# A change to a kernel

A Trainium2 kernel in raw Bass. Each change is traced through the code before it is run; then its result is given, and at the end why.

## The inputs

From the reference program:

~~~python
kernel_name = 'mk_metaformer_d1_conv_nhwc128_r4_08de2f'
~~~

The reference program's inputs, by name, type and shape:

~~~text
x: float32 [16, 56, 56, 32]
L0_conv_w_qkv: float32 [32, 96]
L0_conv_b_qkv: float32 [96]
L0_conv_w_proj: float32 [32, 32]
L0_conv_b_proj: float32 [32]
L0_conv_rel_table: float32 [169, 4]
L0_ffn_router_w: float32 [32, 8]
L0_ffn_router_b: float32 [8]
L0_ffn_expert_w: float32 [8, 32, 32]
L0_ffn_expert_b: float32 [8, 32]
~~~

## The kernel

This version passes the check below. Parts that the changes do not touch are left out, as marked.

~~~python
from contextlib import ExitStack
import numpy as np
import concourse.bass as bass
from concourse import mybir
F32 = mybir.dt.float32
F32R = mybir.dt.float32r
BF16 = mybir.dt.bfloat16
ALU = mybir.AluOpType
ACT = mybir.ActivationFunctionType
AX = mybir.AxisListType.X
IMAGES, SIDE, C = 16, 56, 32
WS, SHIFT, HEADS = 7, 3, 4
D = C // HEADS
SCALE = float(D) ** -0.5
N = WS * WS
E = 8
UNITS = 16
ROWS = 2 * SIDE
A = 4
Q = 16
TOK = A * WS
COLS = Q * N
HALF = COLS // 2
EVEN = N + 1
PAD = 64
SLOT = 32
HN = HEADS * N
GROUPS = 4
LN1_EPS, LN2_EPS = 1e-6, 1e-5
BELOW_ALL = -3.0e38
ROW_CUTS = ((0, 48), (48, 53), (53, 56))
COL_CUTS = ((0, 25), (25, 28))
TRANSFERS = 2 * len(ROW_CUTS) * len(COL_CUTS)
PRE_FILLS = 12
TOKEN_FILLS = 5
WEIGHT_FILLS = 19
AHEAD = 6
MIX_PRODUCTS = (5, 9, 13, 16)
SHIFT_STEP = 2
TOP2_STEPS = 22
GAP_STEP = 11
NORM1 = ("load", "norm1_center", "norm1_square", "norm1_scale")
PRE_ORDER = ("keep", "xt", "xt", "prepare", "qk", "qk", "qk", "qk", "place", "v", "v", "ob", "ob", "obt", "obt")
LATE = ("replicate", "wt", "mix", "mix_drain", "final", "store")
SIDE_TASKS = {
    (0, 0): [("replicate", 0)], (0, 1): [("xt", 0)], (0, 2): [("xt", 1)], (1, 0): [("wt", 0), ("qk", 0)],
    (1, 1): [("y", 0)], (1, 2): [("y", 1)], (2, 0): [("qk", 1), ("back", 0)], (2, 2): [("back", 1)],
    (3, 0): [("qk", 2), ("keep", 0), ("load", 0)], (3, 1): [("norm2_center", 0), ("qk", 3)],
    (3, 2): [("mix", 0), ("place", 0)], (4, 0): [("mix", 1)], (4, 1): [("norm2_square", 0)],
    (4, 2): [("mix", 2), ("norm2_scale", 0)], (5, 0): [("mix", 3)], (5, 1): [("v", 0)], (5, 2): [("mix", 4)],
    (6, 0): [("mix", 5)], (6, 2): [("mix", 6)], (7, 0): [("x2t", 0), ("mix", 7)], (7, 1): [("x2t", 1)],
    (7, 2): [("mix", 8)], (8, 0): [("router", 0), ("mix", 9)], (8, 1): [("v", 1)],
    (8, 2): [("mix", 10), ("top2_pick", 0)], (9, 0): [("mix", 11)], (9, 1): [("top2_pick", 1)],
    (9, 2): [("mix", 12), ("mix_drain", 0)], (10, 0): [("top2_exp", 0), ("mix", 13)], (10, 1): [("ob", 0)],
    (10, 2): [("mix", 14), ("top2_weigh", 0)], (11, 0): [("mix", 15)], (11, 1): [("ob", 1), ("top2_weigh", 1)],
    (11, 2): [("mix", 16)], (12, 0): [("mix_drain", 1)], (12, 1): [("obt", 0), ("norm1_center", 0)],
    (12, 2): [("final", 0)], (13, 0): [("final", 1)], (13, 1): [("norm1_square", 0)],
    (13, 2): [("obt", 1), ("store", 0)], (14, 0): [("norm1_scale", 0)],
}
class Unit:
    def __init__(self, n, slab, par, number=None):
        self.n, self.slab, self.par = n, slab, par
        self.number = number
    def has_before(self, back):
        return self.number is None or self.number >= back
    def has_after(self):
        return self.number is None or self.number < UNITS - 1
    def after(self):
        return Unit(self.n + 1, None, None)
    def before(self, back):
        return Unit(self.n - back, None, None)
def fixed(n):
    return Unit(n, n // 2, n % 2, n)
def in_loop(it, offset):
    return Unit(it * 2 + offset, it + offset // 2, offset % 2)
def macro_step(older, post, att, ahead, next_unit):
    def side(place):
        for name, i in SIDE_TASKS.get(place, ()):
            unit = (next_unit if name in NORM1 else ahead if name in PRE_ORDER else
                    older if name in LATE else post)
            if unit is not None:
                yield name, unit, i
    for s in range(Q):
        yield "scores", att, s
        yield from side((s, 0))
        unit, q = (att, s + AHEAD) if s + AHEAD < Q else (ahead, s + AHEAD - Q)
        if unit is not None:
            yield "maximum", unit, q
            if q % 4 == 3:
                yield "split", unit, q // 4
        yield from side((s, 1))
        yield "pv", att, s
        if s % 4 == 0:
            unit = att if s else post
            if unit is not None:
                yield "normalise", unit, (s // 4 - 1) % GROUPS
        yield from side((s, 2))
        if s % 4 == 3:
            yield "pv_drain", att, s // 4
        if s % 4 == SHIFT_STEP:
            g = (s // 4 + 1) % GROUPS
            if g or ahead is not None:
                yield "shift", att if g else ahead, g
def program(eng):
    unit = [fixed(n) for n in range(UNITS)] + [None, None]
    for name in NORM1:
        yield name, unit[0], 0
    for k, name in enumerate(PRE_ORDER):
        yield name, unit[0], PRE_ORDER[:k].count(name)
        if name == "keep":
            yield "load", unit[1], 0
    for name in NORM1[1:]:
        yield name, unit[1], 0
    for q in range(AHEAD):
        yield "maximum", unit[0], q
        if q == 3:
            yield "split", unit[0], 0
    yield "shift", unit[0], 0
    yield from macro_step(None, None, *unit[0:3])
    yield from macro_step(None, *unit[0:4])
    yield from macro_step(*unit[0:5])
    yield from macro_step(*unit[1:6])
    with eng.Fori(0, (UNITS - 6) // 2) as it:
        near = [in_loop(it, 2 + k) for k in range(6)]
        yield from macro_step(*near[0:5])
        yield from macro_step(*near[1:6])
    yield from macro_step(*unit[UNITS - 4:UNITS + 1])
    yield from macro_step(*unit[UNITS - 3:UNITS + 2])
    tasks = [task for place in sorted(SIDE_TASKS) for task in SIDE_TASKS[place]]
    yield "normalise", unit[UNITS - 1], GROUPS - 1
    for name, i in tasks:
        if name not in NORM1 + PRE_ORDER:
            yield name, unit[UNITS - 2] if name in LATE else unit[UNITS - 1], i
    for name, i in tasks:
        if name in LATE:
            yield name, unit[UNITS - 1], i
def shape_constants():
    jj, ii = np.arange(N) // WS, np.arange(N) % WS
# ... lines 139 to 161 left out
    rank = np.tile(np.arange(E, 0, -1, dtype=np.float32), (128, 1))
# ... lines 163 to 167 left out
CONST_COLS = {"ident": 128, "z_sel": 128, "mask": 4 * PAD, "rank": E}
CONST_BF16_COLS = {"identb": 128, "first3": 128, "shift_sel": 4 * 2 * 128, "weight_sel": E * 128}
WEIGHT_COLS = {"wq": 128, "wk": 128, "biases": 4, "wv": 4 * C, "w_proj_o": 2 * C, "w_proj_b": 4 * 128,
               "wr": A * E, "rb": E, "bv_raw": C, "eb_raw": 128, "we": 2 * C}
def side_by_side(parts, cols):
    whole = np.zeros((128, sum(cols.values())), np.float32)
    c0 = 0
    for name, n in cols.items():
        flat = parts[name].reshape(parts[name].shape[0], n)
        whole[:flat.shape[0], c0:c0 + n] = flat
        c0 += n
    return whole
# ... lines 180 to 209 left out
def metaformer_block(nc, x, weights, rel_table, consts, consts_bf16, out):
    with ExitStack() as ctx:
        def sb(name, shape, dt=F32):
            return ctx.enter_context(nc.sbuf_tensor(name, shape, dt))
        def bank(name):
            return ctx.enter_context(nc.psum_tensor(name, [128, 512], F32))
# ... lines 216 to 226 left out
        rank = part["rank"][0:ROWS, :]
# ... lines 228 to 246 left out
        minus_half = sb("minus_half", [ROWS, TOK])
# ... lines 248 to 258 left out
        obt = [sb(f"obt{i}", [128, 2, 8, N]) for i in range(2)]
# ... lines 260 to 263 left out
        oe = [sb(f"oe{i}", [128, 4, 2, N]) for i in range(2)]
        rz = [sb(f"rz{i}", [128, 4, 2, N]) for i in range(2)]
        on = sb("on", [128, 2, Q, N])
# ... lines 267 to 271 left out
        logits, pick1, pick2 = (sb(n, [ROWS, TOK, E]) for n in ("logits", "pick1", "pick2"))
        tmp, mixw = sb("tmp", [ROWS, TOK, E]), sb("mixw", [ROWS, TOK, E])
        top = sb("top", [ROWS, 8, TOK])
        w_parts = sb("w_parts", [ROWS, WS, 3, A * E], BF16)
# ... lines 276 to 278 left out
        ps_max, ps_scores, ps_pv, ps_small = bank("ps_max"), bank("ps_scores"), bank("ps_pv"), bank("ps_small")
        ps_pre, ps_acc = bank("ps_pre"), bank("ps_acc")
        ps_token, ps_weight = bank("ps_token"), bank("ps_weight")
        per_unit = {
# ... lines 283 to 286 left out
            "rstd2": 1, "normed2": 1,
            "pre_filled": PRE_FILLS, "pre_drained": PRE_FILLS,
            "q_placed": 16 * A * HEADS, "k_placed": 16 * A,
            "max_filled": Q, "max_taken": Q, "shift_rounded": GROUPS, "shift_split": GROUPS,
            "shift_turned": GROUPS, "shift_rows_ready": GROUPS,
            "scores_filled": Q, "probs_ready": Q, "pv_done": Q, "pv_drained": GROUPS,
            "sums_spread": GROUPS, "sums_inverted": GROUPS, "o_normed": GROUPS,
            "projected": 2, "y_drained": 2, "sum_drained": 2,
            "token_filled": TOKEN_FILLS, "token_drained": TOKEN_FILLS,
            "weight_filled": WEIGHT_FILLS, "weight_drained": WEIGHT_FILLS,
            "top2_step": TOP2_STEPS, "gap_exp": 1, "x4_ready": 16 * 4 * A, "mixed": 4,
        }
        def sem(name):
            return ctx.enter_context(nc.semaphore(name))
# ... lines 301 to 333 left out
        sums_spread = sem("sums_spread")
        sums_inverted = sem("sums_inverted")
        o_normed = sem("o_normed")
# ... lines 337 to 341 left out
        weight_filled = sem("weight_filled")
# ... lines 343 to 356 left out
        weights_ready = sem("weights_ready")
        def upto(name, unit, i=None):
            k = per_unit[name]
            return unit.n * k + (k if i is None else i + 1)
        def over(s, n):
            return s.unsqueeze(2).to_broadcast([s.shape[0], s.shape[1], n])
        def pieces(dram, tile, unit):
# ... lines 364 to 371 left out
        def rel_loads():
            line = (2 * WS - 1) * HEADS
            for g in range(2):
                for mj in range(WS):
                    row = PAD * g + mj * WS
                    yield (rel_raw[row:row + WS, :, :, :].rearrange("p i j h -> p i (j h)"),
                           bass.AP(rel_table.tensor, rel_table.offset + mj * HEADS, [[line, WS], [line, WS], [1, WS * HEADS]]))
# ... lines 379 to 381 left out
        def _(sp):
            def load(v, _):
                if v.has_before(1):
                    sp.wait_ge(centered1, upto("centered1", v.before(1)))
                    sp.wait_ge(x_kept_ready, upto("x_kept_ready", v.before(1)))
                for tile, dram in pieces(x, xin, v):
                    sp.dma_start(tile, dram).then_inc(x_loaded, 16)
            def keep(v, _):
                sp.wait_ge(x_loaded, upto("x_loaded", v))
                if v.has_before(2):
                    sp.wait_ge(token_drained, upto("token_drained", v.before(2), 1))
                sp.dma_start(x_kept[v.par].rearrange("p j k c -> p (j k c)"),
                             xin.rearrange("p j k c -> p (j k c)")).then_inc(x_kept_ready, 16)
# ... lines 395 to 410 left out
            def replicate(w, _):
                sp.wait_ge(token_drained, upto("token_drained", w, 3))
                if w.has_before(1):
                    sp.wait_ge(mixed, upto("mixed", w.before(1)))
                for a in range(A):
                    for e in range(4):
                        sp.dma_start(x4[C * e:C * e + C, a, :], x2t[C * a:C * a + C, :]).then_inc(x4_ready, 16)
            def store(w, _):
                sp.wait_ge(weight_drained, upto("weight_drained", w))
                for tile, dram in pieces(out, x2[w.par], w):
                    sp.dma_start(dram, tile).then_inc(out_stored, 16)
            for step, unit, i in program(sp):
# ... lines 423 to 430 left out
                elif step == "store":
                    store(unit, i)
            sp.wait_ge(out_stored, UNITS * per_unit["out_stored"])
        @block.gpsimd
        def _(pool):
            def norm1_center(v, _):
                pool.wait_ge(mean1, upto("mean1", v))
                if v.has_before(1):
                    pool.wait_ge(pre_filled, upto("pre_filled", v.before(1), 1))
                nc.gpsimd.tensor_tensor(
                    xc1[:, :, :, :], xin.rearrange("p j k c -> p k j c"),
                    st1[:, 1, :].rearrange("p (j k) -> p k j", j=A).unsqueeze(3).to_broadcast([ROWS, WS, A, C]),
                    ALU.add).then_inc(centered1, 1)
            def norm1_scale(v, _):
                pool.wait_ge(var1, upto("var1", v))
                nc.gpsimd.tensor_tensor(st1[:, 4, :], st1[:, 3, :], minus_half[:, :], ALU.pow).then_inc(rstd1, 1)
                pool.wait_ge(rstd1, upto("rstd1", v))
                pool.wait_ge(squared1, upto("squared1", v))
                xc = xc1[:, :, :, :].rearrange("p k j c -> p (k j) c")
                nc.gpsimd.tensor_tensor(xc, xc, over(st1[:, 4, :], C), ALU.mult).then_inc(normed1, 1)
            def norm2_center(w, _):
                pool.wait_ge(mean2, upto("mean2", w))
                if w.has_before(1):
                    pool.wait_ge(token_filled, upto("token_filled", w.before(1), 3))
                nc.gpsimd.tensor_tensor(
                    xc2[:, :, :, :], x2[w.par].rearrange("p j k c -> p k j c"),
                    st2[:, 1, :].rearrange("p (j k) -> p k j", j=A).unsqueeze(3).to_broadcast([ROWS, WS, A, C]),
                    ALU.add).then_inc(centered2, 1)
            def norm2_scale(w, _):
                pool.wait_ge(var2, upto("var2", w))
                nc.gpsimd.tensor_tensor(st2[:, 4, :], st2[:, 3, :], minus_half[:, :], ALU.pow).then_inc(rstd2, 1)
                pool.wait_ge(rstd2, upto("rstd2", w))
                pool.wait_ge(squared2, upto("squared2", w))
                xc = xc2[:, :, :, :].rearrange("p k j c -> p (k j) c")
                nc.gpsimd.tensor_tensor(xc, xc, over(st2[:, 4, :], C), ALU.mult).then_inc(normed2, 1)
            def normalise(u, g):
                pool.wait_ge(sums_inverted, upto("sums_inverted", u, g))
                pool.wait_ge(pv_drained, upto("pv_drained", u, g))
                if g == 0:
                    if u.has_before(1):
                        pool.wait_ge(projected, upto("projected", u.before(1), 1))
                nc.gpsimd.tensor_tensor(
                    on[:, :, 4 * g:4 * g + 4, :], oe[g % 2].rearrange("p q s n -> p s q n"),
                    rz[g % 2].rearrange("p q s n -> p s q n"), ALU.mult).then_inc(o_normed, 1)
            nc.gpsimd.memset(minus_half[:, :], -0.5)
            nc.gpsimd.memset(qbd[0][:, :, :, :], 0.0)
            nc.gpsimd.memset(kz[0][:, :, :, :], 0.0).then_inc(zeroed_even, 1)
            for step, unit, i in program(pool):
                if step == "norm1_center":
                    norm1_center(unit, i)
                elif step == "norm1_scale":
                    norm1_scale(unit, i)
                elif step == "norm2_center":
                    norm2_center(unit, i)
                elif step == "norm2_scale":
                    norm2_scale(unit, i)
                elif step == "normalise":
                    normalise(unit, i)
                elif step == "place" and unit.number == 0:
                    nc.gpsimd.memset(qbd[1][:, :, :, :], 0.0)
                    nc.gpsimd.memset(kz[1][:, :, :, :], 0.0)
                    nc.gpsimd.memset(mr[1][:, :], 0.0).then_inc(zeroed_odd, 1)
        @block.scalar
        def _(act):
            def norm1_square(v, _):
                if v.has_before(3):
                    act.wait_ge(sqsum2, upto("sqsum2", v.before(3)))
# ... lines 498 to 502 left out
            def norm2_square(w, _):
                if w.number is None or w.number + 2 < UNITS:
                    act.wait_ge(sqsum1, upto("sqsum1", Unit(w.n + 2, None, None)))
                else:
                    act.wait_ge(sqsum2, upto("sqsum2", w.before(1)))
                act.wait_ge(centered2, upto("centered2", w))
                nc.scalar.activation(sq[:, :, :, :], xc2[:, :, :, :], ACT.Square).then_inc(squared2, 1)
# ... lines 510 to 560 left out
            def shift_drain(u, g):
# ... lines 562 to 567 left out
                if u.number == 0 and g == 1:
                    act.wait_ge(zeroed_odd, 1)
                nc.scalar.copy(mr[g % 2][0:32, :], ps_small[0:32, 0:HN // 2].bitcast(BF16)).then_inc(shift_rows_ready, 1)
            def exponentials(u, q):
                act.wait_ge(scores_filled, upto("scores_filled", u, q))
# ... lines 573 to 576 left out
                        act.wait_ge(pv_done, upto("pv_done", u.before(1), q + Q - 2))
                nc.scalar.activation(pt[q % 2][:, :, :, :].rearrange("p s h n -> p (s h n)"),
                                          ps_scores[:, 0:2 * HN], ACT.Exp).then_inc(probs_ready, 1)
            def pv_drain(u, g):
                act.wait_ge(pv_done, upto("pv_done", u, 4 * g + 3))
                if g >= 2:
                    act.wait_ge(o_normed, upto("o_normed", u, g - 2))
                else:
                    if u.has_before(1):
                        act.wait_ge(o_normed, upto("o_normed", u.before(1), g + 2))
                nc.scalar.copy(oe[g % 2][:, :, :, :].rearrange("p q s n -> p (q s n)"), ps_pv[:, 0:HALF]).then_inc(pv_drained, 1)
            def y_drain(w, b):
                act.wait_ge(projected, upto("projected", w, b))
                if b == 0:
                    if w.has_before(2):
                        act.wait_ge(weight_filled, upto("weight_filled", w.before(2)))
                    elif w.has_before(1):
                        act.wait_ge(token_filled, upto("token_filled", w.before(1), 1))
                nc.scalar.activation(
                    ym[:, :, SIDE * b:SIDE * b + SIDE].rearrange("p k (i j) -> p i k j", j=WS),
                    ps_acc[:, 0:HALF].rearrange("p (i k j) -> p i k j", k=WS, j=WS), ACT.Identity,
                    bias=biases[:, 2:3]).then_inc(y_drained, 1)
            def x2t_drain(w, i):
# ... lines 600 to 604 left out
                nc.scalar.copy(x2t[:, c0:c1], ps_token[:, 0:c1 - c0]).then_inc(token_drained, 1)
            def top2_exp(w, _):
                act.wait_ge(top2_step, upto("top2_step", w, GAP_STEP))
                nc.scalar.activation(top[:, 3, :], top[:, 2, :], ACT.Exp).then_inc(gap_exp, 1)
            def wt_drain(w, _):
                act.wait_ge(weight_filled, upto("weight_filled", w, 0))
                nc.scalar.copy(wt[:, :], ps_weight[0:96, 0:COLS // 2].bitcast(BF16)).then_inc(weight_drained, 1)
            def mix_drain(w, half):
                act.wait_ge(mixed, upto("mixed", w, 2 * half + 1))
                if half == 0:
                    if w.has_after():
                        act.wait_ge(token_filled, upto("token_filled", w.after(), 1))
                    else:
                        act.wait_ge(weight_filled, upto("weight_filled", w.before(1)))
                nc.scalar.copy(ym[:, :, :].rearrange("p k r -> p (k r)")[:, HALF * half:HALF * half + HALF],
                                    ps_acc[:, 0:HALF]).then_inc(sum_drained, 1)
            act.dma_start(const_tile[:, :], consts).then_inc(consts_loaded, 16)
            act.dma_start(weight_tile[:, :], weights).then_inc(weights_loaded, 16)
# ... lines 623 to 660 left out
        def _(dve):
            def norm1_center(v, _):
                dve.wait_ge(x_loaded, upto("x_loaded", v))
                if v.has_before(1):
                    dve.wait_ge(centered1, upto("centered1", v.before(1)))
                nc.vector.tensor_reduce(st1[:, 0, :], xin.rearrange("p j k c -> p (j k) c"), AX, ALU.add).then_inc(sum1, 1)
                dve.wait_ge(sum1, upto("sum1", v))
                nc.vector.tensor_scalar(st1[:, 1, :], st1[:, 0, :], -1.0 / C, None, ALU.mult).then_inc(mean1, 1)
            def norm1_scale(v, _):
                dve.wait_ge(squared1, upto("squared1", v))
                if v.has_before(1):
                    dve.wait_ge(normed1, upto("normed1", v.before(1)))
                nc.vector.tensor_reduce(st1[:, 2, :], sq[:, :, :, :].rearrange("p k j c -> p (k j) c"), AX, ALU.add).then_inc(sqsum1, 1)
                dve.wait_ge(sqsum1, upto("sqsum1", v))
                nc.vector.tensor_scalar(st1[:, 3, :], st1[:, 2, :], 1.0 / C, LN1_EPS, ALU.mult, ALU.add).then_inc(var1, 1)
            def norm2_center(w, _):
                dve.wait_ge(token_drained, upto("token_drained", w, 1))
                if w.has_before(1):
                    dve.wait_ge(centered2, upto("centered2", w.before(1)))
                nc.vector.tensor_reduce(st2[:, 0, :], x2[w.par].rearrange("p j k c -> p (j k) c"), AX, ALU.add).then_inc(sum2, 1)
                dve.wait_ge(sum2, upto("sum2", w))
                nc.vector.tensor_scalar(st2[:, 1, :], st2[:, 0, :], -1.0 / C, None, ALU.mult).then_inc(mean2, 1)
            def norm2_scale(w, _):
                dve.wait_ge(squared2, upto("squared2", w))
                if w.has_before(1):
                    dve.wait_ge(normed2, upto("normed2", w.before(1)))
                nc.vector.tensor_reduce(st2[:, 2, :], sq[:, :, :, :].rearrange("p k j c -> p (k j) c"), AX, ALU.add).then_inc(sqsum2, 1)
                dve.wait_ge(sqsum2, upto("sqsum2", w))
                nc.vector.tensor_scalar(st2[:, 3, :], st2[:, 2, :], 1.0 / C, LN2_EPS, ALU.mult, ALU.add).then_inc(var2, 1)
            def maximum(u, q):
                dve.wait_ge(max_filled, upto("max_filled", u, q))
                nc.vector.tensor_reduce(
                    mx[(q // 4) % 2][:, :, q % 4, :],
                    ps_max[0:2 * N, 0:2 * A * EVEN].rearrange("p (s a m) -> p s a m", s=2, a=A)[:, :, :, 0:N], AX, ALU.max).then_inc(max_taken, 1)
            def split(u, g):
                m = mx[g % 2].rearrange("p s q a -> p s (q a)")
                hi, lo = ms[g % 2][:, :, 0, :], ms[g % 2][:, :, 1, :]
                dve.wait_ge(max_taken, upto("max_taken", u, 4 * g + 3))
                if g >= 2:
                    dve.wait_ge(shift_turned, upto("shift_turned", u, g - 2))
                else:
                    if u.has_before(1):
                        dve.wait_ge(shift_turned, upto("shift_turned", u.before(1), g + 2))
                nc.vector.tensor_scalar(hi, m, -1.0, None, ALU.mult).then_inc(shift_rounded, 1)
                dve.wait_ge(shift_rounded, upto("shift_rounded", u, g))
                nc.vector.scalar_tensor_tensor(out=lo, in0=m, scalar=-1.0, in1=hi, op0=ALU.mult,
                                                    op1=ALU.subtract).then_inc(shift_split, 1)
            def normalise(u, g):
                dve.wait_ge(sums_spread, upto("sums_spread", u, g))
                if g >= 2:
                    dve.wait_ge(o_normed, upto("o_normed", u, g - 2))
                else:
                    if u.has_before(1):
                        dve.wait_ge(o_normed, upto("o_normed", u.before(1), g + 2))
                nc.vector.reciprocal(rz[g % 2][:, :, :, :].rearrange("p q s n -> p (q s n)"),
                                          ps_small[:, 0:HALF]).then_inc(sums_inverted, 1)
            def residual(w, i):
                dve.wait_ge(token_filled, upto("token_filled", w, i))
                dve.wait_ge(x_kept_ready, upto("x_kept_ready", w))
                k0, k1 = (0, 4) if i == 0 else (4, 7)
                if i == 0:
                    if w.has_before(2):
                        dve.wait_ge(out_stored, upto("out_stored", w.before(2)))
                nc.vector.tensor_tensor(
                    x2[w.par][:, :, k0:k1, :].rearrange("p j k c -> p k j c"),
                    ps_token[0:ROWS, 0:(k1 - k0) * 128].rearrange("p (k j c) -> p k j c", j=A, c=C),
                    x_kept[w.par][:, :, k0:k1, :].rearrange("p j k c -> p k j c"), ALU.add).then_inc(token_drained, 1)
            def router(w, _):
                dve.wait_ge(token_filled, upto("token_filled", w, 4))
                nc.vector.tensor_tensor(
                    logits[:, :, :], ps_token[0:ROWS, 0:TOK * E].rearrange("p (t e) -> p t e", e=E),
                    rb[:, :].unsqueeze(1).to_broadcast([ROWS, TOK, E]), ALU.add).then_inc(token_drained, 1)
            at = [0]
            def link(ins, w):
                ins.then_inc(top2_step, 1)
                dve.wait_ge(top2_step, upto("top2_step", w, at[0]))
                at[0] += 1
            def largest(w, vals, m, r, pick):
                tt, V = nc.vector.tensor_tensor, nc.vector
                link(V.tensor_reduce(top[:, m, :], vals, AX, ALU.max), w)
                link(tt(tmp[:, :, :], vals, over(top[:, m, :], E), ALU.is_equal), w)
                link(tt(tmp[:, :, :], tmp[:, :, :], rank[:, :].unsqueeze(1).to_broadcast([ROWS, TOK, E]), ALU.mult), w)
                link(V.tensor_reduce(top[:, r, :], tmp[:, :, :], AX, ALU.max), w)
                link(tt(pick, tmp[:, :, :], over(top[:, r, :], E), ALU.is_equal), w)
            def top2_pick(w, i):
                if i == 0:
                    at[0] = 0
                    dve.wait_ge(token_drained, upto("token_drained", w, 4))
                    largest(w, logits[:, :, :], 0, 7, pick1[:, :, :])
                else:
                    link(nc.vector.scalar_tensor_tensor(out=logits[:, :, :], in0=pick1[:, :, :], scalar=BELOW_ALL,
                                                        in1=logits[:, :, :], op0=ALU.mult, op1=ALU.add), w)
                    largest(w, logits[:, :, :], 1, 6, pick2[:, :, :])
                    if w.has_before(1):
                        dve.wait_ge(gap_exp, upto("gap_exp", w.before(1)))
                    assert at[0] == GAP_STEP
                    link(nc.vector.tensor_tensor(top[:, 2, :], top[:, 1, :], top[:, 0, :], ALU.subtract), w)
            def top2_weigh(w, i):
                tt, V = nc.vector.tensor_tensor, nc.vector
                if i == 0:
                    dve.wait_ge(gap_exp, upto("gap_exp", w))
                    link(V.tensor_scalar(top[:, 4, :], top[:, 3, :], 1.0, None, ALU.add), w)
                    link(V.reciprocal(top[:, 5, :], top[:, 4, :]), w)
                    link(tt(top[:, 4, :], top[:, 3, :], top[:, 5, :], ALU.mult), w)
                    link(tt(pick1[:, :, :], pick1[:, :, :], over(top[:, 5, :], E), ALU.mult), w)
                    link(tt(pick2[:, :, :], pick2[:, :, :], over(top[:, 4, :], E), ALU.mult), w)
                    link(tt(mixw[:, :, :], pick1[:, :, :], pick2[:, :, :], ALU.add), w)
                    return
                parts = [w_parts[:, :, k, :] for k in range(3)]
                whole = mixw[:, :, :].rearrange("p (k j) e -> p k (j e)", j=A)
                rest = tmp[:, :, :].rearrange("p (k j) e -> p k (j e)", j=A)
                if w.has_before(1):
                    dve.wait_ge(weight_filled, upto("weight_filled", w.before(1), 0))
                link(V.tensor_copy(parts[0], whole), w)
                link(tt(rest, whole, parts[0], ALU.subtract), w)
                link(V.tensor_copy(parts[1], rest), w)
                link(tt(parts[2], rest, parts[1], ALU.subtract), w)
                assert at[0] == TOP2_STEPS, at[0]
            def mix(w, i):
                if i == 16:
                    return
                half, eh, a = i // E, i // A % 2, i % A
                dve.wait_ge(weight_filled, upto("weight_filled", w, 1 + i))
                if i == 0:
                    dve.wait_ge(x4_ready, upto("x4_ready", w))
                if eh == 0 and half:
                    dve.wait_ge(mixed, upto("mixed", w, 0))
                elif eh == 0:
                    if w.has_before(1):
                        dve.wait_ge(mixed, upto("mixed", w.before(1), 2))
                tokens = x4[:, a, HALF * half:HALF * half + HALF]
                nc.vector.tensor_tensor(tokens if eh else zt[:, a, :], ps_weight[:, 0:HALF], tokens,
                                        ALU.mult).then_inc(weight_drained, 1)
            def final(w, i):
                dve.wait_ge(weight_filled, upto("weight_filled", w, 17 + i))
                k0, k1 = (0, 4) if i == 0 else (4, 7)
                tokens = x2[w.par][:, :, k0:k1, :].rearrange("p j k c -> p k j c")
                nc.vector.tensor_tensor(
                    tokens, ps_weight[0:ROWS, 0:(k1 - k0) * 128].rearrange("p (k j c) -> p k j c", j=A, c=C),
                    tokens, ALU.add).then_inc(weight_drained, 1)
            V = nc.vector
            def ones(buf):
                for g in range(2):
                    ins = V.memset(buf[PAD * g:PAD * g + N, :, :, :, 16 + D * g:16 + D * g + D].rearrange(
                        "p q s h t -> p (q s h) t"), 1.0)
                return ins
            count = [0]
            def chain(ins):
                ins.then_inc(weight_step, 1)
                count[0] += 1
                dve.wait_ge(weight_step, count[0])
# ... lines 812 to 845 left out
            for step, unit, i in program(dve):
# ... lines 847 to 858 left out
                    dve.wait_ge(odd_v_zeroed, 1)
                    ones(vb[1]).then_inc(odd_v_zeroed, 1)
                elif step == "maximum":
                    maximum(unit, i)
                elif step == "split":
                    split(unit, i)
                elif step == "normalise":
                    normalise(unit, i)
                elif step == "back":
                    residual(unit, i)
                elif step == "router":
                    router(unit, i)
                elif step == "top2_pick":
                    top2_pick(unit, i)
                elif step == "top2_weigh":
                    top2_weigh(unit, i)
                elif step == "mix":
                    mix(unit, i)
                elif step == "final":
                    final(unit, i)
        @block.tensor
        def _(pe):
# ... lines 881 to 889 left out
            def qk(v, i):
                pe.wait_ge(pre_drained, upto("pre_drained", v, 1 + i))
                b = i % 2
                mm(ps_pre[:, 0:HALF], (wq if i < 2 else wk)[:, :],
                        xt[:, 8 * b:8 * b + 8, :, :].rearrange("p q k i -> p (q k i)"), start=True, stop=True).then_inc(pre_filled, 1)
            def v_products(v, i):
# ... lines 896 to 904 left out
                ins.then_inc(pre_filled, 1)
            def ob(v, i):
                pe.wait_ge(pre_drained, upto("pre_drained", v, 7 + i))
                for hh in range(2):
# ... lines 909 to 933 left out
                             qbd[u.par][:, q, 2 * s:2 * s + 2, :].rearrange("p h n -> p (h n)").bitcast(F32R),
                             kz[u.par][:, q, :, 0:EVEN].bitcast(F32R), start=True, stop=True)
                ins.then_inc(max_filled, 1)
            def shift_turn(u, g):
                pe.wait_ge(shift_split, upto("shift_split", u, g))
                if g >= 2:
                    pe.wait_ge(sums_inverted, upto("sums_inverted", u, g - 2))
                else:
                    if u.has_before(1):
                        pe.wait_ge(sums_inverted, upto("sums_inverted", u.before(1), g + 2))
                if g or u.has_before(1):
                    pe.wait_ge(shift_rows_ready, upto("shift_rows_ready", u, g - 1))
                for s in range(2):
                    ins = nc.tensor.transpose(
                        ps_small[0:32, :].bitcast(BF16)[:, 2 * N * s:2 * N * s + 2 * N],
                        ms[g % 2][:, s, :, :].rearrange("p k r -> p (k r)"), identb[0:2 * N, 0:2 * N])
                ins.then_inc(shift_turned, 1)
# ... lines 951 to 972 left out
            def normalise(u, g):
                pe.wait_ge(pv_drained, upto("pv_drained", u, g))
                if g < GROUPS - 1:
                    pe.wait_ge(shift_rows_ready, upto("shift_rows_ready", u, g + 1))
                elif u.number != UNITS - 1:
                    pe.wait_ge(shift_rows_ready, upto("shift_rows_ready", u.after(), 0))
                if g or u.has_before(1):
                    pe.wait_ge(sums_inverted, upto("sums_inverted", u, g - 1))
                mm(ps_small[:, 0:HALF], z_sel[:, :], oe[g % 2][:, :, :, :].rearrange("p q s n -> p (q s n)"),
                        start=True, stop=True).then_inc(sums_spread, 1)
            def y(w, b):
                if b:
                    pe.wait_ge(y_drained, upto("y_drained", w, 0))
                elif w.has_before(2):
                    pe.wait_ge(sum_drained, upto("sum_drained", w.before(2)))
                elif w.has_before(1):
                    pe.wait_ge(y_drained, upto("y_drained", w.before(1)))
                for hh in range(2):
                    mm(ps_acc[:, 0:HALF], w_proj_b[:, b, hh, :, :].rearrange("p a c -> p (a c)"),
                       obt[w.par][:, hh, :, :].rearrange("p i n -> p (i n)"), start=(hh == 0), stop=False,
                       skip_group_check=True)
                if b == 0:
                    pe.wait_ge(o_normed, upto("o_normed", w))
                for p in range(2):
                    ins = mm(ps_acc[64 * p:64 * p + 64, 0:HALF], w_proj_o[:, :, :].rearrange("p g c -> p (g c)"),
                             on[:, p, 8 * b:8 * b + 8, :].rearrange("p q n -> p (q n)"), start=False, stop=True,
                             skip_group_check=True)
                ins.then_inc(projected, 1)
            def turn_back(bank, i):
                for k in range(*((0, 4) if i == 0 else (4, 7))):
                    ins = nc.tensor.transpose(bank[0:ROWS, (k % 4) * 128:(k % 4) * 128 + 128], ym[:, k, :],
                                              ident[:, :])
                return ins
            def back(w, i):
                pe.wait_ge(y_drained, upto("y_drained", w))
                if i or w.has_before(1):
                    pe.wait_ge(token_drained, upto("token_drained", w, i - 1))
                turn_back(ps_token, i).then_inc(token_filled, 1)
# ... lines 1011 to 1017 left out
            def router(w, _):
                pe.wait_ge(token_drained, upto("token_drained", w, 3))
                for k in range(WS):
                    ins = mm(ps_token[0:ROWS, 32 * k:32 * k + 32], x2t[:, ROWS * k:ROWS * k + ROWS],
                             wr[:, :, :].rearrange("p a e -> p (a e)"), start=True, stop=True)
                ins.then_inc(token_filled, 1)
            def wt_turn(w, _):
# ... lines 1025 to 1027 left out
                for k in range(WS):
                    ins = nc.tensor.transpose(ps_weight[0:96, :].bitcast(BF16)[:, ROWS * k:ROWS * k + ROWS],
                                              w_parts[:, k, :, :].rearrange("p t e -> p (t e)"),
                                              identb[0:ROWS, 0:ROWS])
                ins.then_inc(weight_filled, 1)
            def mix(w, i):
                if i < 16:
                    half, eh, a = i // E, i // A % 2, i % A
                    pe.wait_ge(weight_drained, upto("weight_drained", w, i))
                    mm(ps_weight[:, 0:HALF], weight_sel[:, eh, a, :], wt[:, HALF * half:HALF * half + HALF],
                            start=True, stop=True).then_inc(weight_filled, 1)
                if i not in MIX_PRODUCTS:
                    return
                half, eh = divmod(MIX_PRODUCTS.index(i), 2)
                if eh == 0:
                    if half:
                        pe.wait_ge(sum_drained, upto("sum_drained", w, 0))
                    elif w.has_after():
                        pe.wait_ge(y_drained, upto("y_drained", w.after()))
                    else:
                        pe.wait_ge(sum_drained, upto("sum_drained", w.before(1)))
                    for k in range(3):
                        mm(ps_acc[:, 0:HALF], eb[:, k, :], wt[:, HALF * half:HALF * half + HALF],
                           start=(k == 0), stop=False, skip_group_check=True)
                pe.wait_ge(weight_drained, upto("weight_drained", w, E * half + A * eh + A))
                for a in range(A):
                    tokens = x4[:, a, HALF * half:HALF * half + HALF] if eh else zt[:, a, :]
                    ins = mm(ps_acc[C * a:C * a + C, 0:HALF], we[:, eh, :], tokens, start=False, stop=(eh == 1),
                             skip_group_check=True)
                ins.then_inc(mixed, 1)
            def final(w, i):
                pe.wait_ge(sum_drained, upto("sum_drained", w))
                pe.wait_ge(weight_drained, upto("weight_drained", w, 16 + i))
                turn_back(ps_weight, i).then_inc(weight_filled, 1)
            pe.wait_ge(consts_loaded, 16)
            for step, unit, i in program(pe):
# ... lines 1064 to 1099 left out
def kernel(x, L0_conv_w_qkv, L0_conv_b_qkv, L0_conv_w_proj, L0_conv_b_proj, L0_conv_rel_table,
# ... lines 1101 to 1115 left out
    args = [nc.dram_tensor(name, a.shape, mybir.dt.from_np(a.dtype), kind="ExternalInput").ap()
            for name, a in arrays.items()]
    args.append(nc.dram_tensor("out", (IMAGES, SIDE, SIDE, C), F32, kind="ExternalOutput").ap())
# ... lines 1119 to 1121 left out
~~~

## The check

Each version is built for the chip and then run in the instruction-level simulator with its race detector on. The run must end, and the outputs must be finite and agree with the reference within bounds. A version can fail by a data race, a semaphore race, a deadlock, NaN or inf, wrong values, a read of memory that it has not written, or a refusal by the build. The simulator fills memory that was never written with NaN and refuses most reads of bytes that still belong to an earlier tile.

## Change 1, to the kernel above

~~~diff
--- before.py
+++ after.py
@@ -38,7 +38,7 @@
 MIX_PRODUCTS = (5, 9, 13, 16)
 SHIFT_STEP = 2
 TOP2_STEPS = 22
-GAP_STEP = 11
+GAP_STEP = 9
 NORM1 = ("load", "norm1_center", "norm1_square", "norm1_scale")
 PRE_ORDER = ("keep", "xt", "xt", "prepare", "qk", "qk", "qk", "qk", "place", "v", "v", "ob", "ob", "obt", "obt")
 LATE = ("replicate", "wt", "mix", "mix_drain", "final", "store")
@@ -50,11 +50,11 @@
     (4, 2): [("mix", 2), ("norm2_scale", 0)], (5, 0): [("mix", 3)], (5, 1): [("v", 0)], (5, 2): [("mix", 4)],
     (6, 0): [("mix", 5)], (6, 2): [("mix", 6)], (7, 0): [("x2t", 0), ("mix", 7)], (7, 1): [("x2t", 1)],
     (7, 2): [("mix", 8)], (8, 0): [("router", 0), ("mix", 9)], (8, 1): [("v", 1)],
-    (8, 2): [("mix", 10), ("top2_pick", 0)], (9, 0): [("mix", 11)], (9, 1): [("top2_pick", 1)],
-    (9, 2): [("mix", 12), ("mix_drain", 0)], (10, 0): [("top2_exp", 0), ("mix", 13)], (10, 1): [("ob", 0)],
-    (10, 2): [("mix", 14), ("top2_weigh", 0)], (11, 0): [("mix", 15)], (11, 1): [("ob", 1), ("top2_weigh", 1)],
-    (11, 2): [("mix", 16)], (12, 0): [("mix_drain", 1)], (12, 1): [("obt", 0), ("norm1_center", 0)],
-    (12, 2): [("final", 0)], (13, 0): [("final", 1)], (13, 1): [("norm1_square", 0)],
+    (8, 2): [("mix", 10), ("top2", 0)], (9, 0): [("mix", 11)], (9, 1): [("top2", 1)],
+    (9, 2): [("mix", 12), ("mix_drain", 0)], (10, 0): [("top2", 2), ("mix", 13)], (10, 1): [("top2", 3), ("ob", 0)],
+    (10, 2): [("mix", 14), ("top2_exp", 0)], (11, 0): [("mix", 15), ("top2", 4)], (11, 1): [("ob", 1), ("top2", 5)],
+    (11, 2): [("mix", 16)], (12, 0): [("mix_drain", 1), ("top2", 6)], (12, 1): [("obt", 0), ("norm1_center", 0)],
+    (12, 2): [("final", 0), ("top2", 7)], (13, 0): [("final", 1)], (13, 1): [("norm1_square", 0)],
     (13, 2): [("obt", 1), ("store", 0)], (14, 0): [("norm1_scale", 0)],
 }
 class Unit:
@@ -88,12 +88,17 @@
             yield "maximum", unit, q
             if q % 4 == 3:
                 yield "split", unit, q // 4
+        if s % 4 == 1:
+            unit = att if s > 1 else post
+            if unit is not None:
+                yield "invert", unit, 2 * ((s // 4 - 1) % GROUPS) + 1
         yield from side((s, 1))
         yield "pv", att, s
         if s % 4 == 0:
             unit = att if s else post
             if unit is not None:
                 yield "normalise", unit, (s // 4 - 1) % GROUPS
+                yield "invert", unit, 2 * ((s // 4 - 1) % GROUPS)
         yield from side((s, 2))
         if s % 4 == 3:
             yield "pv_drain", att, s // 4
@@ -128,6 +133,8 @@
     yield from macro_step(*unit[UNITS - 3:UNITS + 2])
     tasks = [task for place in sorted(SIDE_TASKS) for task in SIDE_TASKS[place]]
     yield "normalise", unit[UNITS - 1], GROUPS - 1
+    yield "invert", unit[UNITS - 1], 2 * GROUPS - 2
+    yield "invert", unit[UNITS - 1], 2 * GROUPS - 1
     for name, i in tasks:
         if name not in NORM1 + PRE_ORDER:
             yield name, unit[UNITS - 2] if name in LATE else unit[UNITS - 1], i
@@ -290,7 +297,7 @@
             "max_filled": Q, "max_taken": Q, "shift_rounded": GROUPS, "shift_split": GROUPS,
             "shift_turned": GROUPS, "shift_rows_ready": GROUPS,
             "scores_filled": Q, "probs_ready": Q, "pv_done": Q, "pv_drained": GROUPS,
-            "sums_spread": GROUPS, "sums_inverted": GROUPS, "o_normed": GROUPS,
+            "sums_spread": GROUPS, "sums_inverted": 2 * GROUPS, "o_normed": 2 * GROUPS,
             "projected": 2, "y_drained": 2, "sum_drained": 2,
             "token_filled": TOKEN_FILLS, "token_drained": TOKEN_FILLS,
             "weight_filled": WEIGHT_FILLS, "weight_drained": WEIGHT_FILLS,
@@ -463,16 +470,17 @@
                 pool.wait_ge(squared2, upto("squared2", w))
                 xc = xc2[:, :, :, :].rearrange("p k j c -> p (k j) c")
                 nc.gpsimd.tensor_tensor(xc, xc, over(st2[:, 4, :], C), ALU.mult).then_inc(normed2, 1)
-            def normalise(u, g):
-                pool.wait_ge(sums_inverted, upto("sums_inverted", u, g))
+            def invert(u, i):
+                g, half = divmod(i, 2)
+                quads = slice(2 * half, 2 * half + 2)
+                pool.wait_ge(sums_inverted, upto("sums_inverted", u, i))
                 pool.wait_ge(pv_drained, upto("pv_drained", u, g))
-                if g == 0:
+                if i == 0:
                     if u.has_before(1):
                         pool.wait_ge(projected, upto("projected", u.before(1), 1))
                 nc.gpsimd.tensor_tensor(
-                    on[:, :, 4 * g:4 * g + 4, :], oe[g % 2].rearrange("p q s n -> p s q n"),
-                    rz[g % 2].rearrange("p q s n -> p s q n"), ALU.mult).then_inc(o_normed, 1)
-            nc.gpsimd.memset(minus_half[:, :], -0.5)
+                    on[:, :, 4 * g + 2 * half:4 * g + 2 * half + 2, :], oe[g % 2][:, quads, :, :].rearrange("p q s n -> p s q n"),
+                    rz[g % 2][:, quads, :, :].rearrange("p q s n -> p s q n"), ALU.mult).then_inc(o_normed, 1)
             nc.gpsimd.memset(qbd[0][:, :, :, :], 0.0)
             nc.gpsimd.memset(kz[0][:, :, :, :], 0.0).then_inc(zeroed_even, 1)
             for step, unit, i in program(pool):
@@ -484,8 +492,8 @@
                     norm2_center(unit, i)
                 elif step == "norm2_scale":
                     norm2_scale(unit, i)
-                elif step == "normalise":
-                    normalise(unit, i)
+                elif step == "invert":
+                    invert(unit, i)
                 elif step == "place" and unit.number == 0:
                     nc.gpsimd.memset(qbd[1][:, :, :, :], 0.0)
                     nc.gpsimd.memset(kz[1][:, :, :, :], 0.0)
@@ -580,10 +588,10 @@
             def pv_drain(u, g):
                 act.wait_ge(pv_done, upto("pv_done", u, 4 * g + 3))
                 if g >= 2:
-                    act.wait_ge(o_normed, upto("o_normed", u, g - 2))
+                    act.wait_ge(o_normed, upto("o_normed", u, 2 * (g - 2) + 1))
                 else:
                     if u.has_before(1):
-                        act.wait_ge(o_normed, upto("o_normed", u.before(1), g + 2))
+                        act.wait_ge(o_normed, upto("o_normed", u.before(1), 2 * (g + 2) + 1))
                 nc.scalar.copy(oe[g % 2][:, :, :, :].rearrange("p q s n -> p (q s n)"), ps_pv[:, 0:HALF]).then_inc(pv_drained, 1)
             def y_drain(w, b):
                 act.wait_ge(projected, upto("projected", w, b))
@@ -705,15 +713,17 @@
                 dve.wait_ge(shift_rounded, upto("shift_rounded", u, g))
                 nc.vector.scalar_tensor_tensor(out=lo, in0=m, scalar=-1.0, in1=hi, op0=ALU.mult,
                                                     op1=ALU.subtract).then_inc(shift_split, 1)
-            def normalise(u, g):
+            def invert(u, i):
+                g, half = divmod(i, 2)
                 dve.wait_ge(sums_spread, upto("sums_spread", u, g))
-                if g >= 2:
-                    dve.wait_ge(o_normed, upto("o_normed", u, g - 2))
-                else:
-                    if u.has_before(1):
-                        dve.wait_ge(o_normed, upto("o_normed", u.before(1), g + 2))
-                nc.vector.reciprocal(rz[g % 2][:, :, :, :].rearrange("p q s n -> p (q s n)"),
-                                          ps_small[:, 0:HALF]).then_inc(sums_inverted, 1)
+                if half == 0:
+                    if g >= 2:
+                        dve.wait_ge(o_normed, upto("o_normed", u, 2 * (g - 2) + 1))
+                    else:
+                        if u.has_before(1):
+                            dve.wait_ge(o_normed, upto("o_normed", u.before(1), 2 * (g + 2) + 1))
+                nc.vector.reciprocal(rz[g % 2][:, 2 * half:2 * half + 2, :, :].rearrange("p q s n -> p (q s n)"),
+                                     ps_small[:, HALF // 2 * half:HALF // 2 * half + HALF // 2]).then_inc(sums_inverted, 1)
             def residual(w, i):
                 dve.wait_ge(token_filled, upto("token_filled", w, i))
                 dve.wait_ge(x_kept_ready, upto("x_kept_ready", w))
@@ -735,47 +745,54 @@
                 ins.then_inc(top2_step, 1)
                 dve.wait_ge(top2_step, upto("top2_step", w, at[0]))
                 at[0] += 1
-            def largest(w, vals, m, r, pick):
+            def at_largest(w, vals, m):
+                link(nc.vector.tensor_reduce(top[:, m, :], vals, AX, ALU.max), w)
+                link(nc.vector.tensor_tensor(tmp[:, :, :], vals, over(top[:, m, :], E), ALU.is_equal), w)
+                link(nc.vector.tensor_tensor(tmp[:, :, :], tmp[:, :, :],
+                                             rank[:, :].unsqueeze(1).to_broadcast([ROWS, TOK, E]), ALU.mult), w)
+            def first_of_them(w, r, pick):
+                link(nc.vector.tensor_reduce(top[:, r, :], tmp[:, :, :], AX, ALU.max), w)
+                link(nc.vector.tensor_tensor(pick, tmp[:, :, :], over(top[:, r, :], E), ALU.is_equal), w)
+            def top2(w, i):
                 tt, V = nc.vector.tensor_tensor, nc.vector
-                link(V.tensor_reduce(top[:, m, :], vals, AX, ALU.max), w)
-                link(tt(tmp[:, :, :], vals, over(top[:, m, :], E), ALU.is_equal), w)
-                link(tt(tmp[:, :, :], tmp[:, :, :], rank[:, :].unsqueeze(1).to_broadcast([ROWS, TOK, E]), ALU.mult), w)
-                link(V.tensor_reduce(top[:, r, :], tmp[:, :, :], AX, ALU.max), w)
-                link(tt(pick, tmp[:, :, :], over(top[:, r, :], E), ALU.is_equal), w)
-            def top2_pick(w, i):
                 if i == 0:
                     at[0] = 0
                     dve.wait_ge(token_drained, upto("token_drained", w, 4))
-                    largest(w, logits[:, :, :], 0, 7, pick1[:, :, :])
-                else:
-                    link(nc.vector.scalar_tensor_tensor(out=logits[:, :, :], in0=pick1[:, :, :], scalar=BELOW_ALL,
-                                                        in1=logits[:, :, :], op0=ALU.mult, op1=ALU.add), w)
-                    largest(w, logits[:, :, :], 1, 6, pick2[:, :, :])
+                    at_largest(w, logits[:, :, :], 0)
+                elif i == 1:
+                    first_of_them(w, 7, pick1[:, :, :])
+                    link(V.scalar_tensor_tensor(out=logits[:, :, :], in0=pick1[:, :, :], scalar=BELOW_ALL,
+                                                in1=logits[:, :, :], op0=ALU.mult, op1=ALU.add), w)
+                elif i == 2:
+                    at_largest(w, logits[:, :, :], 1)
                     if w.has_before(1):
                         dve.wait_ge(gap_exp, upto("gap_exp", w.before(1)))
                     assert at[0] == GAP_STEP
-                    link(nc.vector.tensor_tensor(top[:, 2, :], top[:, 1, :], top[:, 0, :], ALU.subtract), w)
-            def top2_weigh(w, i):
-                tt, V = nc.vector.tensor_tensor, nc.vector
-                if i == 0:
+                    link(tt(top[:, 2, :], top[:, 1, :], top[:, 0, :], ALU.subtract), w)
+                elif i == 3:
+                    first_of_them(w, 6, pick2[:, :, :])
+                elif i == 4:
                     dve.wait_ge(gap_exp, upto("gap_exp", w))
                     link(V.tensor_scalar(top[:, 4, :], top[:, 3, :], 1.0, None, ALU.add), w)
                     link(V.reciprocal(top[:, 5, :], top[:, 4, :]), w)
                     link(tt(top[:, 4, :], top[:, 3, :], top[:, 5, :], ALU.mult), w)
+                elif i == 5:
                     link(tt(pick1[:, :, :], pick1[:, :, :], over(top[:, 5, :], E), ALU.mult), w)
                     link(tt(pick2[:, :, :], pick2[:, :, :], over(top[:, 4, :], E), ALU.mult), w)
                     link(tt(mixw[:, :, :], pick1[:, :, :], pick2[:, :, :], ALU.add), w)
-                    return
-                parts = [w_parts[:, :, k, :] for k in range(3)]
-                whole = mixw[:, :, :].rearrange("p (k j) e -> p k (j e)", j=A)
-                rest = tmp[:, :, :].rearrange("p (k j) e -> p k (j e)", j=A)
-                if w.has_before(1):
-                    dve.wait_ge(weight_filled, upto("weight_filled", w.before(1), 0))
-                link(V.tensor_copy(parts[0], whole), w)
-                link(tt(rest, whole, parts[0], ALU.subtract), w)
-                link(V.tensor_copy(parts[1], rest), w)
-                link(tt(parts[2], rest, parts[1], ALU.subtract), w)
-                assert at[0] == TOP2_STEPS, at[0]
+                else:
+                    parts = [w_parts[:, :, k, :] for k in range(3)]
+                    whole = mixw[:, :, :].rearrange("p (k j) e -> p k (j e)", j=A)
+                    rest = tmp[:, :, :].rearrange("p (k j) e -> p k (j e)", j=A)
+                    if i == 6:
+                        if w.has_before(1):
+                            dve.wait_ge(weight_filled, upto("weight_filled", w.before(1), 0))
+                        link(V.tensor_copy(parts[0], whole), w)
+                        link(tt(rest, whole, parts[0], ALU.subtract), w)
+                    else:
+                        link(V.tensor_copy(parts[1], rest), w)
+                        link(tt(parts[2], rest, parts[1], ALU.subtract), w)
+                        assert at[0] == TOP2_STEPS, at[0]
             def mix(w, i):
                 if i == 16:
                     return
@@ -862,16 +879,14 @@
                     maximum(unit, i)
                 elif step == "split":
                     split(unit, i)
-                elif step == "normalise":
-                    normalise(unit, i)
+                elif step == "invert":
+                    invert(unit, i)
                 elif step == "back":
                     residual(unit, i)
                 elif step == "router":
                     router(unit, i)
-                elif step == "top2_pick":
-                    top2_pick(unit, i)
-                elif step == "top2_weigh":
-                    top2_weigh(unit, i)
+                elif step == "top2":
+                    top2(unit, i)
                 elif step == "mix":
                     mix(unit, i)
                 elif step == "final":
@@ -937,10 +952,10 @@
             def shift_turn(u, g):
                 pe.wait_ge(shift_split, upto("shift_split", u, g))
                 if g >= 2:
-                    pe.wait_ge(sums_inverted, upto("sums_inverted", u, g - 2))
+                    pe.wait_ge(sums_inverted, upto("sums_inverted", u, 2 * (g - 2) + 1))
                 else:
                     if u.has_before(1):
-                        pe.wait_ge(sums_inverted, upto("sums_inverted", u.before(1), g + 2))
+                        pe.wait_ge(sums_inverted, upto("sums_inverted", u.before(1), 2 * (g + 2) + 1))
                 if g or u.has_before(1):
                     pe.wait_ge(shift_rows_ready, upto("shift_rows_ready", u, g - 1))
                 for s in range(2):
@@ -977,7 +992,7 @@
                 elif u.number != UNITS - 1:
                     pe.wait_ge(shift_rows_ready, upto("shift_rows_ready", u.after(), 0))
                 if g or u.has_before(1):
-                    pe.wait_ge(sums_inverted, upto("sums_inverted", u, g - 1))
+                    pe.wait_ge(sums_inverted, upto("sums_inverted", u, 2 * g - 1))
                 mm(ps_small[:, 0:HALF], z_sel[:, :], oe[g % 2][:, :, :, :].rearrange("p q s n -> p (q s n)"),
                         start=True, stop=True).then_inc(sums_spread, 1)
             def y(w, b):
~~~

### Trace

1. Hunks in order.
 - `GAP_STEP` goes from 11 to 9.
 - `SIDE_TASKS`: `top2_pick` and `top2_weigh` become `top2` 0 to 7; `top2_exp` moves to (10,2).
 - `macro_step` and the tail of `program` gain `invert` steps, two per group.
 - `per_unit`: `sums_inverted` and `o_normed` become 8 per unit.
 - Pool: `normalise` becomes `invert(u, i)` on half slices of `on`, `oe`, `rz`; the line `nc.gpsimd.memset(minus_half[:, :], -0.5)` goes; dispatch changes.
 - ACT `pv_drain`: new `o_normed` indices.
 - DVE: `invert` in halves of `rz` and `ps_small`; top-2 chain recut over `top`, `tmp`, `pick1`, `pick2`, `logits`, `w_parts`; dispatch changes.
 - PE: `shift_turn` and `normalise` take new `sums_inverted` indices.

2. Top-2 counts. `top2` 0 makes 3 links (0..2). `top2` 1 makes 2 + 1 (3..5). `top2` 2 makes 3 (6..8), so `assert at[0] == GAP_STEP` sees 9, and the subtract is link 9. `top2` 3 gives 10, 11; `top2` 4 gives 12..14; `top2` 5 gives 15..17; `top2` 6 gives 18, 19; `top2` 7 gives 20, 21. The final assert sees 22. ACT waits `upto("top2_step", w, 9)` = 22n + 10, exactly the increment of the subtract that writes `top[:, 2, :]`.

3. Does the new order disturb data? `first_of_them(w, 6, ...)` reads `tmp`, left by link 8; link 9 touches only `top`. The subtract overwrites `top[:, 2, :]` after `gap_exp` of the preceding unit. ACT writes `top[:, 3, :]` after link 9 of the same unit, which lies behind all earlier reads in the fully waited DVE chain. `top2` 4 waits `gap_exp` before reading it. ACT's exponential at (10,2) precedes DVE's wait at (11,0) in the common program, and needs only link 9 from (10,0), so no cycle forms. `tmp` is reused as `rest` in `top2` 6, after `pick2` was made. In the tail, sorted places give 0, 1, 2, 3, exp, 4, 5, 6, 7, also in order.

4. `w_parts`: `top2` 6 waits `upto("weight_filled", w.before(1), 0)`, the preceding unit's transpose, before writing part 0; `top2` 7 writes the other parts later on the same queue. `wt` for this unit sits at (1,0) of the next macro step, behind (12,2). The wait inside `wt_turn` is left out, and `top2_step` keeps its name and total of 22.

5. Shapes of the halves. HALF is 16*49/2 = 392, so HALF // 2 = 196. `rz[g % 2][:, 2 * half:2 * half + 2, :, :]` has 2*2*49 = 196 elements, matching columns 0:196 and 196:392. On Pool, `oe` and `rz` slices become [p, 2, 2, 49] and `on` columns 4g+2*half to +2 match. Group 3, half 1 ends at 16 = Q. All Pool operands are SBUF; the PSUM read stays on DVE. The rearrange merges whole contiguous quads.

6. `sums_inverted` waits. PE `normalise(u, g)` waits 8n + 2g: g = 0 gives all of the preceding unit, g = 3 gives six halves, hence groups 0 to 2. `shift_turn(u, 2)` waits 8n + 2, both halves of group 0; `shift_turn(u, 0)` waits 8(n-1) + 6, both halves of group 2. Could PE write `ps_small` while DVE reads half 1? In `macro_step`, normalise 0 is at s = 4, half 1 at s = 5, shift 2 at s = 6, whose wait includes the second half. At s = 0, 1, 2 the same holds with `post` group 3: `shift_turn(att, 1)` waits 8(n-1) + 8. The bank stays exclusive.

7. Can that order deadlock? At s = 5 DVE does maximum 11, split 2, then half 1 of group 0. Split 2 waits `shift_turned(u, 0)`, issued one macro step earlier. `sums_spread` for group 0 comes from PE at s = 4. The shift at s = 6 then has both of its inputs. At s = 13 split 0 of `ahead` waits `shift_turned(before, 2)` from s = 6. No wait points forward here.

8. `o_normed`. `pv_drain(u, 2)` waits 8n + 2, group 0 fully normed; `pv_drain(u, 0)` waits 8(n-1) + 6. These protect `oe`. DVE's half 0 takes the same counts before overwriting `rz[g % 2]`, and half 1 stands behind it on the same queue. PE `y(w, 0)` waits `upto("o_normed", w)` = 8n + 8; its last Pool half is at s = 1 before `side((s, 1))`, where y 0 stands. Pool's write of `on` for i = 0 at s = 4 waits `projected` of the preceding unit, from y 1 at (1,2); i = 1 to 7 follow it. The tail yields invert 6 and 7 before y, so unit 15 reaches 8 as well.

9. The removed Pool line. Who writes `minus_half` now? It is allocated as `sb("minus_half", [ROWS, TOK])`. Its readers are `nc.gpsimd.tensor_tensor(st1[:, 4, :], st1[:, 3, :], minus_half[:, :], ALU.pow)` in `norm1_scale` and its twin in `norm2_scale`. The former writer was the deleted memset on [112, 28] values. The remaining Pool prologue clears only `qbd[0]` and `kz[0]`; no added line in the diff writes `minus_half`, and no printed line does. Could a left-out line do so? The deleted memset filled the whole tile; the printed code leaves no writer.

10. When is it met? `program` opens with the four `NORM1` steps for unit 0. Pool passes `mean1`, centers, waits `var1` = 1, then executes the pow with `minus_half` unwritten. Every partition's exponent is simulator NaN filling, so `rstd1`, `xc1`, the projections and the output are all tainted. This precedes every invert or top2 step and needs no particular schedule.

11. Weighing: the recut semaphores close with exact counts (steps 2 to 8). The certain fault is the unwritten exponent tile at the first `norm1_scale`. The never-written read is the cause and comes first; NaN in the output is its consequence, and the checker might name it that way. Forecast: the run fails at a read of memory that was never written.

Verdict before the run: it reads memory that it has not written, or goes out of bounds (chance of passing: 4 in 100).

### Result

The version read memory that it had not written, or went out of bounds.

~~~text
RuntimeError: Attempt to read data for sbuf tensor minus_half (id: 17) accessed memory that's uninitialized
~~~

## Trying a fix

Step 9 of the trace already found this fault: the message names the sbuf tensor `minus_half`, whose only printed writer, the Pool memset with -0.5, the change deleted. Step 10 gives the first reader, the pow in `norm1_scale` of unit 0. The repair has to restore that one line ahead of Pool's program.

~~~diff
--- before.py
+++ after.py
@@ -482,4 +482,5 @@
                     on[:, :, 4 * g + 2 * half:4 * g + 2 * half + 2, :], oe[g % 2][:, quads, :, :].rearrange("p q s n -> p s q n"),
                     rz[g % 2][:, quads, :, :].rearrange("p q s n -> p s q n"), ALU.mult).then_inc(o_normed, 1)
+            nc.gpsimd.memset(minus_half[:, :], -0.5)
             nc.gpsimd.memset(qbd[0][:, :, :, :], 0.0)
             nc.gpsimd.memset(kz[0][:, :, :, :], 0.0).then_inc(zeroed_even, 1)
~~~

The restored memset fills all of `minus_half` in Pool's prologue, before both pow readers, exactly as in the passing version, and it adds no semaphore count and no space. The remaining risk is a second fault that the early stop hid, in the halved `sums_inverted` and `o_normed` counts or the recut top-2 chain. Steps 2 to 8 find those counts and their order closed, so a pass is likely. Chance of passing: 90 in 100.

The patched version passed the check.

The run confirms that the restored memset clears the read fault and that no second fault stops the check; the patched version was not run on a chip. The patch cures the fault; of the change it takes back only the deletion of that memset, and it gives up no overlap that the change made. The forecast's "halved `sums_inverted` and `o_normed` counts" is false: both totals double, from `GROUPS` to `2 * GROUPS` per unit; only the work per increment is halved.

## Why change 1 failed

The rule, from the check's text, is that a version can fail by a read of memory that it has not written; here `minus_half` must be written before the pow reads it. Before the change the Pool prologue did this. Writer and readers are Pool instructions on the same 112 partitions, and by the Trainium skill's GPSIMD page a core starts its share of the next instruction after finishing its share of the last.

On a chip the exponent would be whatever bytes SBUF held, so both layer norms would scale by an arbitrary power. The code settles that harm; not run.

The trace in hindsight. The verdict before the run was right. Step 9 decided it by asking who writes the tile after the deletion, and step 10 placed the first read. Step 4 left the wait inside `wt_turn` open, and step 9 rested on printed lines for the absence of another writer. Step 10 is wrong in its details of the spread: `rstd1` is a semaphore, and the value that the pow writes is `st1[:, 4, :]`; the simulator refused the read itself, so no NaN travelled on to `xc1` or the output. The message settles step 9, and also the doubt in step 11 over whether the checker would name NaN instead. The pass of the patched version agrees with steps 2 to 8 in the simulator.

To carry over. When a change rewrites a function next to one-time setup lines, list each deleted write and, where its tile is still read, find another writer of the bytes before their first read; here the exponent of both layer norms lost its only printed writer.
